# A change to a kernel

A Trainium2 kernel in raw Bass. Each change is traced through the code before it is run; then its result is given, and at the end why.

## The inputs

From the reference program:

~~~python
kernel_name = 'mk_hybrid_d1_jaxref_r8_0c2336'
~~~

The reference program's inputs, by name, type and shape:

~~~text
L0_attn_a_hidden_states: float32 [2, 512, 256]
L0_attn_a_Wq: float32 [256, 2048]
L0_attn_a_Wk: float32 [256, 2048]
L0_attn_a_Wv: float32 [256, 2048]
L0_attn_a_Ww: float32 [256, 2048]
L0_attn_a_cq: float32 [2048, 4]
L0_attn_a_ck: float32 [2048, 4]
L0_attn_a_cv: float32 [2048, 4]
L0_attn_a_Wf1: float32 [256, 128]
L0_attn_a_Wf2: float32 [128, 2048]
L0_attn_a_Wb: float32 [256, 16]
L0_attn_a_Wg1: float32 [256, 128]
L0_attn_a_Wg2: float32 [128, 2048]
L0_attn_a_bg2: float32 [2048]
L0_attn_a_norm_w: float32 [128]
L0_attn_a_Wo: float32 [2048, 256]
L0_attn_b_q_w: float32 [256, 256]
L0_attn_b_k_w: float32 [256, 256]
L0_attn_b_v_w: float32 [256, 256]
L0_attn_b_q_b: float32 [256]
L0_attn_b_k_b: float32 [256]
L0_attn_b_v_b: float32 [256]
L0_attn_b_out_w: float32 [256, 256]
L0_attn_b_out_b: float32 [256]
L0_ffn_wq: float32 [256, 2048]
L0_ffn_bq: float32 [2048]
L0_ffn_wk: float32 [256, 2048]
L0_ffn_bk: float32 [2048]
L0_ffn_wv: float32 [256, 2048]
L0_ffn_bv: float32 [2048]
L0_ffn_wo: float32 [2048, 256]
L0_ffn_bo: float32 [256]
L0_ffn_ln1_w: float32 [256]
L0_ffn_ln1_b: float32 [256]
L0_ffn_ln2_w: float32 [256]
L0_ffn_ln2_b: float32 [256]
L0_ffn_w_gate: float32 [256, 4]
L0_ffn_we1: float32 [4, 256, 256]
L0_ffn_be1: float32 [4, 256]
L0_ffn_we2: float32 [4, 256, 256]
L0_ffn_be2: float32 [4, 256]
~~~

## The kernel

This version passes the check below. Parts that the changes do not touch are left out, as marked.

~~~python
from contextlib import ExitStack
import numpy as np
import concourse.bass as bass
from concourse import mybir
F32 = mybir.dt.float32
U32 = mybir.dt.uint32
BF16 = mybir.dt.bfloat16
ALU = mybir.AluOpType
ACT = mybir.ActivationFunctionType
AX = mybir.AxisListType
P = 128
B, T, D = 2, 512, 256
NT = B * T // P
CH = T // P
DC = D // P
EPS = 1e-5
H = 16
HG = 4
NG = H // HG
LEVELS = 7
LOW = 5
QB = 32
SLOT_SCALE = float(P) ** -0.5
FH = 16
# ... lines 25 to 34 left out
    eye = np.eye(P, dtype=np.float32)
# ... lines 36 to 47 left out
    scale = np.float32(P ** -0.5)
# ... lines 49 to 70 left out
        self.eng, self.sem, self.base, self.total, self.n = eng, sem, at * total, total, 0
# ... lines 72 to 77 left out
class Core:
# ... lines 79 to 82 left out
        self.bank = [self.four[:, n] for n in range(4)]
        self.bank += [ctx.enter_context(nc.psum_tensor(f"bank{n}", [P, 512], F32)) for n in range(4, 8)]
        self.x = self.sb("x", [P, NT, D])
        self.xT = self.sb("xT", [P, DC, B * T])
        self.eye = self.sb("eye", [P, P])
# ... lines 88 to 100 left out
    def sb(self, name, shape, dt=F32, ctx=None):
        return (ctx or self.ctx).enter_context(self.nc.sbuf_tensor(name, shape, dt))
    def sem(self, name):
        self.sems.append(self.nc.alloc_semaphore(name))
        return self.sems[-1]
# ... lines 106 to 110 left out
def layer_norm(k, src, dst, turned, weight=None, bias=None, ready=None, loads=None):
# ... lines 112 to 114 left out
    before = k.norms_turned
# ... lines 116 to 185 left out
KINDS = ("w", "k", "v", "q")
UNITS = [(kind, b, h) for kind in KINDS for b in range(B) for h in range(HG)]
NU, NTURN = len(UNITS), 3 * B * HG
TURNS = [(c, what) for c in range(CH)
         for what in [("decayed", l) for l in range(1, LEVELS)] + [("decayed", LEVELS)] * (c < CH - 1)
         + ["scores", "slots"] + ["keys"] * (c < CH - 1)]
PRODUCTS = [(c, what) for c in range(CH)
# ... lines 193 to 207 left out
def slot_attention(k):
    nc, d = k.nc, k.d
    with ExitStack() as ctx:
        def sb(name, shape, dt=F32):
            return k.sb(name, shape, dt, ctx)
        sem = k.sem
        masks = sb("masks", [P, LOW * 64 + QB + LOW * QB // 2])
        low_f, low_g = sb("low_f", [P, B * T]), sb("low_g", [P, B * T])
        beta = sb("beta", [P, NT, H])
        taps = sb("taps", [P, 3, H, 4])
        beta_g, taps_g = sb("beta_g", [P, NT, HG]), sb("taps_g", [P, 3, HG, 4])
        nw = sb("nw", [P, 1])
        wring = [sb(f"wring{n}", [P, DC, HG * P]) for n in range(2)]
        wf2, wg2 = sb("wf2", [P, HG * P]), sb("wg2", [P, HG * P])
        bg2 = sb("bg2", [P, HG * P])
        wo = sb("wo_a", [P, HG, D])
        qT, kT, wT, gT = (sb(n, [P, B, HG, T]) for n in ("qT", "kT", "wT", "gT"))
        kv = sb("kv", [P, B, CH, HG, 2 * P])
        bw = sb("bw", [P, B, CH, HG, P])
        ss_w, rt_w = sb("ss_w", [P, NT, HG]), sb("rt_w", [P, NT, HG])
        ss_o, rt_o = sb("ss_o", [P, NT, HG]), sb("rt_o", [P, NT, HG])
        sums, nmax = sb("sums", [P, B, HG]), sb("nmax", [P, B, HG])
        work = sb("work", [P, WORK_WORDS])
        a_const = sem("a_const")
        low_made, low_kept = sem("low_made"), sem("low_kept")
        layer_norm(k, k.x, qT[:, 0].rearrange("p h t -> p (h t)").rearrange("p (t n) -> p t n", n=D), True)
        wlow = work[:, 0:2 * DC * P].rearrange("p (m c n) -> p m c n", m=2, c=DC)
        wb = work[:, 2 * DC * P:2 * DC * P + DC * H].rearrange("p (c n) -> p c n", c=DC)
        with nc.Block() as block:
            @block.sync
            def _(sp):
# ... lines 239 to 244 left out
                sp.dma_start(nw[:], d["norm_w"].rearrange("(p a) -> p a", a=1)).then_inc(a_const, 16)
            @block.tensor
            def _(pe):
# ... lines 248 to 255 left out
                for t in range(NT):
                    for c in range(DC):
                        last = nc.tensor.matmul(k.bank[4][:, t * H:(t + 1) * H], k.xT[:, c, t * P:(t + 1) * P],
                                                wb[:, c, :], start=(c == 0), stop=(c == DC - 1))
                last.then_inc(low_made, 1)
            @block.scalar
            def _(act):
                for m, low in enumerate((low_f, low_g)):
                    for half in range(2):
                        act.wait_ge(low_made, 2 * m + half + 1)
                        nc.scalar.activation(low[:, half * 512:half * 512 + 512], k.bank[2 * m + half][:],
                                             ACT.Copy).then_inc(low_kept, 1)
                act.wait_ge(low_made, 5)
# ... lines 269 to 281 stand in the diff
        used = [sem(f"used_{b}") for b in range(B)]
        paired = [sem(f"paired_{b}") for b in range(B)]
        masked = [sem(f"masked_{b}") for b in range(B)]
        assembled = [sem(f"assembled_{b}") for b in range(B)]
        zeroed = sem("zeroed")
        out_kept = [sem(f"out_kept_{b}") for b in range(B)]
        chain_w = [sem(f"chain_w_{b}") for b in range(B)]
        chain_v = [sem(f"chain_v_{b}") for b in range(B)]
        chain_s = [sem(f"chain_s_{b}") for b in range(B)]
        chain_e = sem("chain_e")
        scored = [sem(f"scored_{b}") for b in range(B)]
        maxed = [sem(f"maxed_{b}") for b in range(B)]
# ... lines 294 to 300 stand in the diff
        def part(words):
            at[0] += words
            assert at[0] <= WORK_WORDS
            return work[:, at[0] - words:at[0]]
        hv = "p (h n) -> p h n"
        at[0] = 0
        cbuf = [part(512) for _ in range(4)]
        vtmp = [part(512) for _ in range(2)]
        sq = part(CH * HG * P).rearrange("p (c h n) -> p c h n", c=CH, h=HG)
        at[0] = 0
        U = [part(512).rearrange(hv, h=HG) for _ in range(B)]
        UT = [[part(512).rearrange(hv, h=HG) for _ in range(2)] for _ in range(B)]
# ... lines 313 to 327 stand in the diff
        def blocks(b, l, c):
            if l == 0:
                return gT[:, b, :, c * P:(c + 1) * P]
            o = P - (P >> (l - 1))
            return EE[b][:, :, o:o + (P >> l)]
        def decay(b, l, c, half):
            e = blocks(b, l, c).rearrange("p h (b s) -> p h b s", s=2)[:, :, :, half:half + 1]
            return e.broadcast_to([P, HG, 64 >> l, 1 << l])
# ... lines 336 to 339 left out
        b3 = lambda n: n[:].rearrange("p (h n) -> p h n", h=HG)
# ... lines 341 to 354 left out
        def pair_tiles(b, c, l):
# ... lines 356 to 361 left out
            else:
                n = 1 << l
                for h in range(HG):
                    for o in range(0, P, 2 * n):
                        yield slice(o, o + n), slice(h * n, (h + 1) * n), u[:, h, o:o + n], r[:, h, o + n:o + 2 * n]
        with nc.Block() as block:
            @block.sync
            def _(sp):
                src = {"w": "Ww", "k": "Wk", "v": "Wv", "q": "Wq"}
                def load(kind, g):
# ... lines 372 to 446 stand in the diff
                            pe.wait_ge(used[b], g * len(PRODUCTS) + i - 1)
                        out = b3(rbank(b, c, what))
                        for h in range(HG):
                            lhsT, rhs = pairs(h)
                            last = nc.tensor.matmul(out[:, h], lhsT, rhs, start=True, stop=True)
                        last.then_inc(made[b], 1)
                    def pair_product(b, c, what, tiles):
                        i = PRODUCTS.index((c, what))
                        pe.wait_ge(used[b], g * len(PRODUCTS) + i - 1)
# ... lines 456 to 459 left out
                    def turn(b, c, what, src):
                        i = TURNS.index((c, what))
                        if i >= 1:
                            pe.wait_ge(kept[b], g * len(TURNS) + i)
# ... lines 464 to 497 left out
                    def outputs_step(n, b, c):
# ... lines 499 to 511 left out
                            pair_product(b, c, ("pair", l), pair_tiles(b, c, l))
# ... lines 513 to 523 left out
                        if n == LEVELS + 6 and c < CH - 1:
                            for half in range(2):
                                what = f"state {half}"
                                i = PRODUCTS.index((c, what))
                                pe.wait_ge(used[b], g * len(PRODUCTS) + i - 1)
                                for h in (2 * half, 2 * half + 1):
                                    last = nc.tensor.matmul(rbank(b, c, what)[:, (h % 2) * 256:(h % 2) * 256 + 256],
                                                            UT[b][LEVELS % 2][:, h], kv[:, b, c, h, :], start=True, stop=True)
                                last.then_inc(made[b], 1)
                    for s in range(SLOTS):
                        for n in range(STEPS):
                            if s < B * CH:
# ... lines 536 to 599 stand in the diff
                    def consume(b, c, what):
                        act.wait_ge(made[b], order(PRODUCTS, g, c, what))
                        if order(PRODUCTS, g, c, what) > 1:
                            act.wait_ge(used[b], order(PRODUCTS, g, c, what) - 1)
                    def copy_keys(b, c, l):
                        act.wait_ge(masked[b], g * CH * 8 + c * 8 + 1 + l)
                        before = slot_before(g, b, c)
                        if before:
                            act.wait_ge(made[before[1]], order(PRODUCTS, before[0], before[2], ("score", l)))
                        act.wait_ge(zeroed, 1)
                        n, src = 1 << l, b3(k.bank[4 * b + 3])
# ... lines 611 to 613 left out
                    def keep_pair(b, c, l):
                        consume(b, c, ("pair", l))
                        n, src = 1 << l, rbank(b, c, ("pair", l))
# ... lines 617 to 619 left out
                    def scores_step(n, b, c):
# ... lines 621 to 629 left out
                        if n == LEVELS + 5:
                            act.wait_ge(turned[b], order(TURNS, g, c, "scores"))
                            act.wait_ge(maxed[b], g * CH + c + 1)
                            for h in range(HG):
                                last = nc.scalar.activation(acc[b][:, h], b3(k.bank[4 * b])[:, h], ACT.Exp, bias=nmax[:, b, h:h + 1],
                                                            scale=SLOT_SCALE, accum_out=sums[:, b, h:h + 1])
                            last.then_inc(kept[b], 1)
                    def outputs_step(n, b, c):
# ... lines 638 to 646 left out
                        if n == LEVELS + 6 and c == 0:
                            for half in range(2):
                                consume(b, c, f"state {half}")
                                nc.scalar.activation(KV[b][:, 2 * half:2 * half + 2].rearrange("p h n -> p (h n)"),
                                                     rbank(b, c, f"state {half}")[:], ACT.Copy).then_inc(used[b], 1)
                        if n == LEVELS + 5:
                            act.wait_ge(paired[b], g * 2 * CH + 2 * c + 2)
                            out = b3(k.bank[4 * b + 3])
                            nc.scalar.activation(chunk(qT, b, c), out, ACT.Copy).then_inc(out_copied, 1)
                            act.wait_ge(out_copied, g * CH * B + c * B + b + 1)
                            for h in range(HG):
                                last = nc.scalar.activation(out[:, h], out[:, h], ACT.Square, accum_out=ss_o[:, b * CH + c, h:h + 1])
                            last.then_inc(out_kept[b], 1)
                    for s in range(SLOTS):
                        for n in range(STEPS):
                            if s < B * CH:
# ... lines 663 to 692 stand in the diff
                    def scores_step(n, b, c):
                        if n < LEVELS:
                            l = n
                            if l == 0 and c:
                                pool.wait_ge(paired[b], g * 2 * CH + 2 * c)
                            if l == LEVELS - 1 and c:
                                pool.wait_ge(used[b], order(PRODUCTS, g, c - 1, "state 1"))
                            eb = blocks(b, l, c).rearrange("p h (b s) -> p h b s", s=2)
                            ins = nc.gpsimd.tensor_tensor(blocks(b, l + 1, c), eb[:, :, :, 0], eb[:, :, :, 1], ALU.mult)
# ... lines 702 to 705 left out
                            if (c, l) in CHAIN_W:
                                src = U[b] if l else chunk(wT, b, c)
                                if l:
                                    pool.wait_ge(turned[b], order(TURNS, g, c, ("decayed", l)))
# ... lines 710 to 712 left out
                        if (c, 0, n - 3) in CHAIN_S:
# ... lines 714 to 716 left out
                            src = S[b] if l else chunk(gT, b, c)
# ... lines 718 to 720 left out
                    def outputs_step(n, b, c):
# ... lines 722 to 724 left out
                        if l >= 0 and (c, 1, l) in CHAIN_S:
                            pool.wait_ge(made[b], order(PRODUCTS, g, c, ("pair", l)))
# ... lines 727 to 732 left out
                                outputs_step(n, (s - 1) % B, (s - 1) // B)
                            if s < B * CH:
                                scores_step(n, s % B, s // B)
                    e.end()
# ... lines 737 to 743 stand in the diff
                    for i, (kind, b, h) in enumerate(UNITS):
# ... lines 745 to 772 stand in the diff
                        if l >= 2:
                            dve.wait_ge(made[b], order(PRODUCTS, g, c, ("score", l - 2)))
                        elif before:
                            dve.wait_ge(made[before[1]], order(PRODUCTS, before[0], before[2], ("score", LOW - 1 - l)))
                        src = halves(b3(k.bank[4 * b + 3]), l)[:, :, :, 1]
                        nc.vector.tensor_tensor(packed(AM[l % 2], l), src, mask(l), ALU.mult).then_inc(masked[b], 1)
                    def take(b, c, what):
                        dve.wait_ge(made[b], order(PRODUCTS, g, c, what))
                        return b3(rbank(b, c, what))
                    def scores_step(n, b, c):
                        if n == 0:
                            dve.wait_ge(paired[b], g * 2 * CH + 2 * c + 1)
                            nc.vector.tensor_tensor(DG, b3(k.bank[4 * b + 3]), eyes, ALU.mult).then_inc(masked[b], 1)
# ... lines 786 to 788 left out
                        if n == 2:
                            dve.wait_ge(used[b], order(PRODUCTS, g, c, "own score"))
                        if 3 <= n < LEVELS + 3:
# ... lines 792 to 794 left out
                            src = packed(take(b, c, ("score", l))[:, :, 0:64], l)
# ... lines 796 to 803 left out
                            ins = nc.vector.tensor_tensor(a, a, packed(tmp[:, :, 0:64], l), ALU.add)
# ... lines 805 to 809 left out
                        if n == LEVELS + 3 and c:
                            src = take(b, c, "state score")
# ... lines 812 to 820 left out
                    def outputs_step(n, b, c):
# ... lines 822 to 833 left out
                        if n == 4:
                            src = rbank(b, c, "own pair")[:, 0:HG * QB].rearrange(hv, h=HG)
# ... lines 836 to 846 left out
                        if 0 <= l < LOW:
# ... lines 848 to 852 left out
                            src = packed(rbank(b, c, ("pair", l))[:, 0:HG * QB // 2].rearrange(hv, h=HG), l)
                            nc.vector.copy_predicated(halves(PD[b], l)[:, :, :, 1], block_mask(l).bitcast(U32), src).then_inc(used[b], 1)
                        if n == LEVELS + 6 and 0 < c < CH - 1:
                            dve.wait_ge(paired[b], g * 2 * CH + 2 * c + 2)
                            if c == 1:
                                dve.wait_ge(used[b], order(PRODUCTS, g, 0, "state 1"))
                            for half in range(2):
                                dve.wait_ge(made[b], order(PRODUCTS, g, c, f"state {half}"))
                                dve.wait_ge(used[b], order(PRODUCTS, g, c, f"state {half}") - 1)
                                src = rbank(b, c, f"state {half}")[:].rearrange("p (h n) -> p h n", h=2)
                                for h in (2 * half, 2 * half + 1):
                                    ins = nc.vector.scalar_tensor_tensor(out=KV[b][:, h], in0=KV[b][:, h], scalar=blocks(b, LEVELS, c)[:, h],
                                                                         in1=src[:, h % 2], op0=ALU.mult, op1=ALU.add)
                                ins.then_inc(used[b], 1)
                    for s in range(SLOTS):
                        if s < B * CH:
                            scores_step(0, s % B, s // B)
                        for n in range(STEPS):
                            if s:
                                outputs_step(n, (s - 1) % B, (s - 1) // B)
# ... lines 873 to 907 stand in the diff
    nc, d = k.nc, k.d
    r = f"_{rep}"
    with ExitStack() as ctx:
        def sb(name, shape, dt=F32):
            return k.sb(name + r, shape, dt, ctx)
        def sem(name):
            return k.sem(name + r)
        HEADS = 4
# ... lines 916 to 924 left out
        wo = sb("wo", [P, FH, D])
# ... lines 926 to 979 left out
                    def load(head, n):
                        for m, name in enumerate(("f_wq", "f_wk", "f_wv")):
                            w = d[name].rearrange("(c p) (h n) -> h p c n", p=P, n=P)[bass.ds(head, 1)]
                            sp.dma_start(wqkv[n][:, m], w.rearrange("h p c n -> (h p) c n")).then_inc(q_in[n], 16)
# ... lines 984 to 993 left out
                    def project(g, u, m):
                        n, b = u // B % HEADS, u % B
                        if m == 0 and b == 0:
                            pe.wait_ge(q_in[n], (g + u // BODY) * 48 + 48)
                        if u:
                            pe.wait_ge((q_flat, k_roped)[m], g * BODY + u)
                        for c in range(DC):
                            last = nc.tensor.matmul(k.bank[(0, 7)[m]][:], wqkv[n][:, m, c, :], k.xT[:, c, b * T:(b + 1) * T],
                                                    start=(c == 0), stop=(c == DC - 1))
                        last.then_inc((q_made, k_made)[m], 1)
# ... lines 1004 to 1229 left out
                    def result(n, pairs):
                        if n >= 2:
                            pe.wait_ge(y_used, n - 1)
                        for i, (lhsT, rhs) in enumerate(pairs):
                            last = nc.tensor.matmul(k.bank[6 + n % 2][:, 0:D], lhsT, rhs, start=(i == 0), stop=(i == len(pairs) - 1))
                        last.then_inc(y_made, 1)
# ... lines 1236 to 1330 left out
        def sb(name, shape, dt=F32):
            return k.sb(name, shape, dt, ctx)
        sem = k.sem
# ... lines 1334 to 1362 left out
        zeroed, c_vmade, c_vkept, x_biased = (sem(f"c_{n}") for n in ("zeroed", "vmade", "vkept", "x_biased"))
# ... lines 1364 to 1374 left out
                def project(i):
                    j, m, b = parts[i]
                    if i >= 2:
                        pe.wait_ge(biased, i - 1)
                    for c in range(DC):
                        last = nc.tensor.matmul(k.bank[i % 2][:], wqk[m][:, c, j * P:(j + 1) * P], k.xT[:, c, b * T:(b + 1) * T],
                                                start=(c == 0), stop=(c == DC - 1))
                    last.then_inc(c_proj, 1)
# ... lines 1383 to 1590 left out
~~~

## The check

Each version is built for the chip and then run in the instruction-level simulator with its race detector on. The run must end, and the outputs must be finite and agree with the reference within bounds. A version can fail by a data race, a semaphore race, a deadlock, NaN or inf, wrong values, a read of memory that it has not written, or a refusal by the build. The simulator fills memory that was never written with NaN and refuses most reads of bytes that still belong to an earlier tile.

## Change 1, to the kernel above

~~~diff
--- before.py
+++ after.py
@@ -269,13 +269,14 @@
                 nc.scalar.activation(beta[:].rearrange("p t h -> p (t h)"), k.bank[4][:, 0:NT * H],
                                      ACT.Sigmoid).then_inc(low_kept, 1)
         w_in = [sem(f"w_in{n}") for n in range(2)]
-        rest_in = sem("rest_in")
+        rest_in, f_in = sem("rest_in"), sem("f_in")
         taps_ready = sem("taps_ready")
         projected, tapped, conved, silued = sem("projected"), sem("tapped"), sem("conved"), sem("silued")
         conv_chain = sem("conv_chain")
         turned1, kept1 = sem("turned1"), sem("kept1")
         gated = sem("gated")
-        squared, w_sums, w_root, w_scale, w_scaled = (sem(n) for n in ("squared", "w_sums", "w_root", "w_scale", "w_scaled"))
+        squared, w_sums, w_power, w_scale, w_scaled = (sem(n) for n in ("squared", "w_sums", "w_power", "w_scale", "w_scaled"))
+        gate_opened = sem("gate_opened")
         turned = [sem(f"turned_{b}") for b in range(B)]
         kept = [sem(f"kept_{b}") for b in range(B)]
         made = [sem(f"made_{b}") for b in range(B)]
@@ -294,7 +295,7 @@
         normed = [sem(f"normed_{b}") for b in range(B)]
         dve_chain = sem("dve_chain")
         out_copied = sem("out_copied")
-        o_var, o_root, o_rstd = sem("o_var"), sem("o_root"), sem("o_rstd")
+        o_var, o_power, o_rstd = sem("o_var"), sem("o_power"), sem("o_rstd")
         gate_made, gate_biased, gate_done = sem("gate_made"), sem("gate_biased"), sem("gate_done")
         y_ready, y_turned, y_kept, y_out, x_added = (sem(n) for n in ("y_ready", "y_turned", "y_kept", "y_out", "x_added"))
         at = [0]
@@ -313,15 +314,15 @@
         S = [part(512).rearrange(hv, h=HG) for _ in range(B)]
         acc = [part(512).rearrange(hv, h=HG) for _ in range(B)]
         EE = [part(512).rearrange(hv, h=HG) for _ in range(B)]
+        KV = [part(1024).rearrange(hv, h=HG) for _ in range(B)]
+        SK = [part(512).rearrange(hv, h=HG) for _ in range(B)]
         PT = [part(512).rearrange(hv, h=HG) for _ in range(B)]
         AM = [part(256).rearrange(hv, h=HG) for _ in range(2)]
         AH = {l: part(256).rearrange(hv, h=HG) for l in range(LOW, LEVELS)}
         DG = part(512).rearrange(hv, h=HG)
         PD = [part(HG * QB).rearrange(hv, h=HG) for _ in range(B)]
-        KV = [part(1024).rearrange(hv, h=HG) for _ in range(B)]
-        SK = [part(512).rearrange(hv, h=HG) for _ in range(B)]
         tmp = part(512).rearrange(hv, h=HG)
-        at[0] = 0
+        at[0] = 5120
         gt = [part(512) for _ in range(2)]
         y = [part(512).rearrange(hv, h=HG) for _ in range(2)]
         yT = [part(512).rearrange(hv, h=HG) for _ in range(2)]
@@ -372,75 +373,121 @@
                     n = KINDS.index(kind) % 2
                     w = d[src[kind]].rearrange("(c p) (g n) -> g p c n", p=P, n=HG * P)
                     sp.dma_start(wring[n][:], w[bass.ds(g, 1)].rearrange("g p c n -> (g p) c n")).then_inc(w_in[n], 16)
+                def decay_weights(g):
+                    sp.dma_start(wf2[:], d["Wf2"].rearrange("p (g n) -> p g n", n=HG * P)[:, bass.ds(g, 1)]
+                                 .rearrange("p g n -> p (g n)")).then_inc(f_in, 16)
                 def rest(g):
-                    sp.dma_start(wf2[:], d["Wf2"].rearrange("p (g n) -> p g n", n=HG * P)[:, bass.ds(g, 1)]
-                                 .rearrange("p g n -> p (g n)")).then_inc(rest_in, 16)
                     sp.dma_start(wg2[:], d["Wg2"].rearrange("p (g n) -> p g n", n=HG * P)[:, bass.ds(g, 1)]
                                  .rearrange("p g n -> p (g n)")).then_inc(rest_in, 16)
                     sp.dma_start(bg2[:], d["bg2"].rearrange("(g n) -> g n", n=HG * P)[bass.ds(g, 1)]
                                  .broadcast_to([P, HG * P])).then_inc(rest_in, 16)
                     sp.dma_start(wo[:], d["Wo"].rearrange("(g h p) n -> g p h n", p=P, h=HG)[bass.ds(g, 1)]
                                  .rearrange("g p h n -> (g p) h n")).then_inc(rest_in, 16)
-                def group(g, last):
+                load("w", 0)
+                load("k", 0)
+                decay_weights(0)
+                for g in range(NG):
+                    sp.wait_ge(projected, g * (NU + 8) + 8)
+                    load("v", g)
+                    sp.wait_ge(projected, g * (NU + 8) + 16)
+                    load("q", g)
+                    if g + 1 < NG:
+                        sp.wait_ge(projected, g * (NU + 8) + 24)
+                        load("w", g + 1)
                     sp.wait_ge(x_added, g * NT + 1)
                     rest(g)
-                    for n, kind in enumerate(("v", "q")):
-                        sp.wait_ge(projected, g * (NU + 8) + 8 * n + 8)
-                        load(kind, g)
-                    if not last:
-                        for n, kind in enumerate(("w", "k")):
-                            sp.wait_ge(projected, g * (NU + 8) + 8 * n + 24)
-                            load(kind, g + 1)
-                load("w", 0)
-                load("k", 0)
-                for g in range(NG - 1):
-                    group(g, False)
-                group(NG - 1, True)
+                    if g + 1 < NG:
+                        sp.wait_ge(projected, g * (NU + 8) + 32)
+                        load("k", g + 1)
+                        sp.wait_ge(projected, g * (NU + 8) + NU + 8)
+                        decay_weights(g + 1)
             @block.tensor
             def _(pe):
-                for g in range(NG):
-                    pe.wait_ge(x_added, g * NT + 1)
+                for g in range(NG + 1):
+                    def gate(t):
+                        if t:
+                            pe.wait_ge(gate_biased, (g - 1) * NT + t)
+                        else:
+                            pe.wait_ge(rest_in, g * 48)
+                        nc.tensor.matmul(k.bank[5][:], low_g[:, t * P:(t + 1) * P], wg2[:], start=True, stop=True).then_inc(gate_made, 1)
+                    def turn_y(t):
+                        pe.wait_ge(y_ready, (g - 1) * NT + t + 1)
+                        if t:
+                            pe.wait_ge(y_kept, (g - 1) * NT + t)
+                        for h in range(HG):
+                            last = nc.tensor.transpose(k.bank[6][:, h * P:(h + 1) * P], y[t % 2][:, h], k.eye[:])
+                        last.then_inc(y_turned, 1)
+                    def result(t):
+                        pe.wait_ge(y_kept, (g - 1) * NT + t + 1)
+                        pe.wait_ge(x_added, (g - 1) * NT + t + 1)
+                        for h in range(HG):
+                            last = nc.tensor.matmul(k.bank[7][:, 0:D], yT[t % 2][:, h], wo[:, h], start=(h == 0), stop=(h == HG - 1))
+                        last.then_inc(y_out, 1)
+                    def project(i):
+                        kind, b, h = UNITS[i]
+                        n = KINDS.index(kind)
+                        if i % 8 == 0:
+                            pe.wait_ge(w_in[n % 2], g * 32 + 16 * (n // 2) + 16)
+                        if i >= 3:
+                            pe.wait_ge(conved, g * NU + i - 2)
+                        for c in range(DC):
+                            last = nc.tensor.matmul(k.bank[i % 3][:], wring[n % 2][:, c, h * P:(h + 1) * P],
+                                                    k.xT[:, c, b * T:(b + 1) * T], start=(c == 0), stop=(c == DC - 1))
+                        last.then_inc(projected, 1)
+                    def decays(j):
+                        i, b, h = NU + j, j // HG, j % HG
+                        if j == 0:
+                            pe.wait_ge(f_in, g * 16 + 16)
+                        if j < 3:
+                            pe.wait_ge(conved, g * NU + i - 2)
+                        else:
+                            pe.wait_ge(gated, g * 8 + j - 2)
+                        nc.tensor.matmul(k.bank[i % 3][:], wf2[:, h * P:(h + 1) * P], low_f[:, b * T:(b + 1) * T],
+                                         start=True, stop=True).then_inc(projected, 1)
                     def turn_unit(i):
-                        kind, b, h = UNITS[i]
-                        src = {"w": wT[:, b, h], "k": kT[:, b, h], "v": vtmp[i % 2]}[kind]
-                        pe.wait_ge(silued, g * NU + i + 1)
+                        if i < NTURN:
+                            kind, b, h = UNITS[i]
+                            pe.wait_ge(silued, g * NU + i + 1)
+                        else:
+                            b, h = (i - NTURN) // HG, (i - NTURN) % HG
+                            if h == 0:
+                                pe.wait_ge(w_scaled, g * 2 + b + 1)
                         if i >= 2:
                             pe.wait_ge(kept1, g * 32 + i - 1)
                         for c in range(CH):
-                            last = nc.tensor.transpose(k.bank[4 + i % 2][:, c * P:(c + 1) * P],
-                                                       src[:, c * P:(c + 1) * P], k.eye[:])
+                            cols = slice(c * P, (c + 1) * P)
+                            src = bw[:, b, c, h, :] if i >= NTURN else {"w": wT[:, b, h], "k": kT[:, b, h], "v": vtmp[i % 2]}[kind][:, cols]
+                            last = nc.tensor.transpose(k.bank[3 + i % 2][:, cols], src, k.eye[:])
                         last.then_inc(turned1, 1)
-                    for i, (kind, b, h) in enumerate(UNITS):
-                        n = KINDS.index(kind)
-                        if i % 8 == 0:
-                            pe.wait_ge(w_in[n % 2], g * 32 + 16 * (n // 2) + 16)
-                        if i >= 4:
-                            pe.wait_ge(conved, g * NU + i - 3)
-                        for c in range(DC):
-                            last = nc.tensor.matmul(k.bank[i % 4][:], wring[n % 2][:, c, h * P:(h + 1) * P],
-                                                    k.xT[:, c, b * T:(b + 1) * T], start=(c == 0), stop=(c == DC - 1))
-                        last.then_inc(projected, 1)
-                        if 2 <= i < NTURN + 2:
+                    if g:
+                        for b in range(B):
+                            pe.wait_ge(out_kept[b], g * CH)
+                            pe.wait_ge(used[b], g * len(PRODUCTS))
+                            pe.wait_ge(kept[b], g * len(TURNS))
+                    if g == NG:
+                        gate(0)
+                        for t in range(NT):
+                            if t + 1 < NT:
+                                gate(t + 1)
+                            turn_y(t)
+                            result(t)
+                        break
+                    for i in range(NU + 8):
+                        if i < NU:
+                            project(i)
+                        else:
+                            decays(i - NU)
+                        if 2 <= i < NTURN + 8 + 2:
                             turn_unit(i - 2)
-                    pe.wait_ge(rest_in, g * 64 + 64)
-                    for i in range(8):
-                        b, h = i // HG, i % HG
-                        if i < 4:
-                            pe.wait_ge(conved, g * NU + NU - 3 + i)
-                        else:
-                            pe.wait_ge(gated, g * 8 + i - 3)
-                        nc.tensor.matmul(k.bank[i % 4][:], wf2[:, h * P:(h + 1) * P], low_f[:, b * T:(b + 1) * T],
-                                         start=True, stop=True).then_inc(projected, 1)
-                    for i in range(8):
-                        b, h = i // HG, i % HG
-                        if i % HG == 0:
-                            pe.wait_ge(w_scaled, g * 2 + b + 1)
-                        pe.wait_ge(kept1, g * 32 + NTURN + i - 1)
-                        for c in range(CH):
-                            last = nc.tensor.transpose(k.bank[4 + i % 2][:, c * P:(c + 1) * P], bw[:, b, c, h, :], k.eye[:])
-                        last.then_inc(turned1, 1)
+                        if g and i % 3 == 0 and 3 <= i < 3 * NT + 3:
+                            turn_y(i // 3 - 1)
+                        if g and i % 3 == 0 and i < 3 * NT:
+                            gate(i // 3)
+                        if g and i % 3 == 2 and 5 <= i < 3 * NT + 5:
+                            result((i - 5) // 3)
                     pe.wait_ge(kept1, g * 32 + 32)
                     pe.wait_ge(gated, g * 8 + 8)
+                    pe.wait_ge(x_added, g * NT + 1)
                     def product(b, c, what, pairs):
                         i = PRODUCTS.index((c, what))
                         if i >= 2:
@@ -536,64 +583,61 @@
                                 scores_step(n, s % B, s // B)
                             if s:
                                 outputs_step(n, (s - 1) % B, (s - 1) // B)
-                    def gate(t):
-                        if t >= 2:
-                            pe.wait_ge(gate_biased, g * NT + t - 1)
-                        nc.tensor.matmul(k.bank[t % 2][:], low_g[:, t * P:(t + 1) * P], wg2[:], start=True, stop=True)\
-                            .then_inc(gate_made, 1)
-                    for b in range(B):
-                        pe.wait_ge(out_kept[b], g * CH + CH)
-                    gate(0)
-                    for t in range(NT):
-                        if t + 1 < NT:
-                            gate(t + 1)
-                        pe.wait_ge(y_ready, g * NT + t + 1)
-                        if t >= 2:
-                            pe.wait_ge(y_kept, g * NT + t - 1)
-                        for h in range(HG):
-                            last = nc.tensor.transpose(k.bank[2 + t % 2][:, h * P:(h + 1) * P], y[t % 2][:, h], k.eye[:])
-                        last.then_inc(y_turned, 1)
-                        pe.wait_ge(y_kept, g * NT + t + 1)
-                        if t >= 2:
-                            pe.wait_ge(x_added, g * NT + t)
-                        for h in range(HG):
-                            last = nc.tensor.matmul(k.bank[4 + t % 2][:, 0:D], yT[t % 2][:, h], wo[:, h], start=(h == 0), stop=(h == HG - 1))
-                        last.then_inc(y_out, 1)
             @block.scalar
             def _(act):
-                for g in range(NG):
-                    dest = {"w": wT, "k": kT, "q": qT}
+                dest = {"w": wT, "k": kT, "q": qT}
+                for g in range(NG + 1):
+                    def open_gate(t):
+                        act.wait_ge(gate_biased, (g - 1) * NT + t + 1)
+                        nc.scalar.activation(gt[t % 2], gt[t % 2], ACT.Tanh, scale=0.5).then_inc(gate_opened, 1)
+                    def keep_y(t):
+                        act.wait_ge(y_turned, (g - 1) * NT + t + 1)
+                        if t >= 2:
+                            act.wait_ge(y_out, (g - 1) * NT + t - 1)
+                        nc.scalar.activation(yT[t % 2], b3(k.bank[6]), ACT.Copy, scale=nw[:]).then_inc(y_kept, 1)
                     def keep_turned(i):
-                        kind, b, h = UNITS[i]
                         act.wait_ge(turned1, g * 32 + i + 1)
-                        out = {"w": bw[:, b, :, h, :], "k": kv[:, b, :, h, 0:P], "v": kv[:, b, :, h, P:]}[kind]
-                        nc.scalar.activation(out, k.bank[4 + i % 2][:].rearrange("p (c n) -> p c n", c=CH), ACT.Copy).then_inc(kept1, 1)
+                        if i < NTURN:
+                            kind, b, h = UNITS[i]
+                            out = {"w": bw[:, b, :, h, :], "k": kv[:, b, :, h, 0:P], "v": kv[:, b, :, h, P:]}[kind]
+                        else:
+                            out = wT[:, (i - NTURN) // HG, (i - NTURN) % HG].rearrange("p (c n) -> p c n", c=CH)
+                        nc.scalar.activation(out, k.bank[3 + i % 2][:].rearrange("p (c n) -> p c n", c=CH), ACT.Copy).then_inc(kept1, 1)
+                    if g == NG:
+                        open_gate(0)
+                        for t in range(NT):
+                            if t + 1 < NT:
+                                open_gate(t + 1)
+                            keep_y(t)
+                        break
                     act.wait_ge(taps_ready, g + 1)
-                    for i in range(NU + 2):
+                    for i in range(NU + 8 + 3):
                         if i < NU:
                             kind, b, h = UNITS[i]
                             act.wait_ge(projected, g * (NU + 8) + i + 1)
                             if i >= 4:
                                 act.wait_ge(silued, g * NU + i - 3)
-                            nc.scalar.activation(cbuf[i % 4], k.bank[i % 4][:], ACT.Copy,
+                            nc.scalar.activation(cbuf[i % 4], k.bank[i % 3][:], ACT.Copy,
                                                  scale=taps_g[:, {"q": 0, "k": 1}.get(kind, 2), h, 3:4]).then_inc(tapped, 1)
                         if 1 <= i <= NU:
                             kind, b, h = UNITS[i - 1]
                             act.wait_ge(conved, g * NU + i)
                             if kind == "v" and i - 1 >= 18:
                                 act.wait_ge(turned1, g * 32 + i - 2)
+                            if kind == "q" and g and h == 0:
+                                act.wait_ge(y_ready, (g - 1) * NT + CH * (b + 1))
                             out = vtmp[(i - 1) % 2] if kind == "v" else dest[kind][:, b, h]
                             nc.scalar.activation(out, cbuf[(i - 1) % 4], ACT.Silu).then_inc(silued, 1)
-                        if 3 <= i < NTURN + 3:
+                        if NU < i <= NU + 8:
+                            j = i - NU - 1
+                            act.wait_ge(projected, g * (NU + 8) + NU + j + 1)
+                            nc.scalar.activation(gT[:, j // HG, j % HG], k.bank[(NU + j) % 3][:], ACT.Sigmoid).then_inc(gated, 1)
+                        if 3 <= i < NTURN + 8 + 3:
                             keep_turned(i - 3)
-                    act.wait_ge(w_sums, g * 3 + 3)
-                    nc.scalar.activation(rt_w[:], ss_w[:], ACT.Sqrt).then_inc(w_root, 1)
-                    for i in range(8):
-                        act.wait_ge(projected, g * (NU + 8) + NU + i + 1)
-                        nc.scalar.activation(gT[:, i // HG, i % HG], k.bank[i % 4][:], ACT.Sigmoid).then_inc(gated, 1)
-                    for i in range(8):
-                        act.wait_ge(turned1, g * 32 + NTURN + i + 1)
-                        nc.scalar.activation(wT[:, i // HG, i % HG], k.bank[4 + i % 2][:], ACT.Copy).then_inc(kept1, 1)
+                        if g and i % 3 == 1 and i < 3 * NT:
+                            open_gate(i // 3)
+                        if g and i % 3 == 1 and 4 <= i < 3 * NT + 4:
+                            keep_y(i // 3 - 1)
                     def keep(b, c, what, out):
                         act.wait_ge(turned[b], order(TURNS, g, c, what))
                         nc.scalar.activation(out, b3(k.bank[4 * b]), ACT.Copy).then_inc(kept[b], 1)
@@ -663,30 +707,29 @@
                                 scores_step(n, s % B, s // B)
                             if s:
                                 outputs_step(n, (s - 1) % B, (s - 1) // B)
-                    act.wait_ge(o_var, g + 1)
-                    nc.scalar.activation(rt_o[:], rt_o[:], ACT.Sqrt).then_inc(o_root, 1)
-                    def gate(t):
-                        act.wait_ge(gate_biased, g * NT + t + 1)
-                        nc.scalar.activation(gt[t % 2], gt[t % 2], ACT.Sigmoid).then_inc(gate_done, 1)
-                    gate(0)
-                    for t in range(NT):
-                        if t + 1 < NT:
-                            gate(t + 1)
-                        act.wait_ge(y_turned, g * NT + t + 1)
-                        if t >= 2:
-                            act.wait_ge(y_out, g * NT + t - 1)
-                        nc.scalar.activation(yT[t % 2], b3(k.bank[2 + t % 2]), ACT.Copy, scale=nw[:]).then_inc(y_kept, 1)
             @block.gpsimd
             def _(pool):
                 for tile in (*PT, *AH.values()):
                     last = nc.gpsimd.memset(tile, 0.0)
                 last.then_inc(zeroed, 1)
-                for g in range(NG):
-                    pool.wait_ge(kept1, g * 32 + 8)
+                for g in range(NG + 1):
+                    if g:
+                        for b in range(B):
+                            pool.wait_ge(out_kept[b], g * CH)
+                        nc.gpsimd.tensor_scalar(rt_o[:], ss_o[:], 1.0 / P, EPS, ALU.mult, ALU.add).then_inc(o_var, 1)
+                        pool.wait_ge(o_var, g)
+                        nc.gpsimd.tensor_scalar(rt_o[:], rt_o[:], -0.5, None, ALU.pow).then_inc(o_rstd, 1)
+                    if g == NG:
+                        break
                     for b in range(B):
+                        pool.wait_ge(kept1, g * 32 + HG * b + HG)
                         if b:
-                            pool.wait_ge(w_sums, g * 3 + 1)
+                            pool.wait_ge(w_sums, g * 2 + 1)
                         nc.gpsimd.tensor_tensor(sq, bw[:, b], bw[:, b], ALU.mult).then_inc(squared, 1)
+                    pool.wait_ge(w_sums, g * 2 + 2)
+                    nc.gpsimd.tensor_scalar(rt_w[:], ss_w[:], 1e-6, -0.5, ALU.add, ALU.pow).then_inc(w_power, 1)
+                    pool.wait_ge(w_power, g + 1)
+                    nc.gpsimd.tensor_tensor(rt_w[:], rt_w[:], beta_g[:], ALU.mult).then_inc(w_scale, 1)
                     pool.wait_ge(gated, g * 8 + 8)
                     pool.wait_ge(kept1, g * 32 + 32)
                     e = Chain(pool, chain_e, g, B * CH * LEVELS)
@@ -737,7 +780,37 @@
             @block.vector
             def _(dve):
                 dve.sem_inc(x_added, 1)
-                for g in range(NG):
+                for g in range(NG + 1):
+                    def bias(t):
+                        dve.wait_ge(gate_made, (g - 1) * NT + t + 1)
+                        if t == 0:
+                            dve.wait_ge(rest_in, g * 48)
+                        nc.vector.tensor_tensor(gt[t % 2], k.bank[5][:], bg2[:], ALU.add).then_inc(gate_biased, 1)
+                    def scale_y(t):
+                        dve.wait_ge(gate_opened, (g - 1) * NT + t + 1)
+                        nc.vector.tensor_scalar(gt[t % 2], gt[t % 2], 0.5, 0.5, ALU.mult, ALU.add).then_inc(gate_done, 1)
+                        dve.wait_ge(gate_done, (g - 1) * NT + t + 1)
+                        dve.wait_ge(o_rstd, g)
+                        if t >= 2:
+                            dve.wait_ge(y_turned, (g - 1) * NT + t - 1)
+                        for h in range(HG):
+                            o = qT[:, t // CH, h, (t % CH) * P:(t % CH + 1) * P]
+                            last = nc.vector.scalar_tensor_tensor(out=y[t % 2][:, h], in0=o, scalar=rt_o[:, t, h:h + 1],
+                                                                  in1=gt[t % 2][:, h * P:(h + 1) * P], op0=ALU.mult, op1=ALU.mult)
+                        last.then_inc(y_ready, 1)
+                    def add(t):
+                        dve.wait_ge(y_out, (g - 1) * NT + t + 1)
+                        nc.vector.tensor_tensor(k.x[:, t], k.x[:, t], k.bank[7][:, 0:D], ALU.add).then_inc(x_added, 1)
+                    if g == NG:
+                        bias(0)
+                        for t in range(NT):
+                            scale_y(t)
+                            if t + 1 < NT:
+                                bias(t + 1)
+                            if t:
+                                add(t - 1)
+                        add(NT - 1)
+                        break
                     nc.vector.tensor_copy(beta_g[:], beta[:, :, bass.ds(g * HG, HG)])
                     nc.vector.tensor_copy(taps_g[:], taps[:, :, bass.ds(g * HG, HG), :]).then_inc(taps_ready, 1)
                     ch = Chain(dve, conv_chain, g, 2 * NU)
@@ -745,28 +818,29 @@
                         dve.wait_ge(tapped, g * NU + i + 1)
                         for j in (2, 1, 0):
                             s = 3 - j
-                            ins = nc.vector.scalar_tensor_tensor(out=cbuf[i % 4][:, s:], in0=k.bank[i % 4][:, 0:T - s],
+                            ins = nc.vector.scalar_tensor_tensor(out=cbuf[i % 4][:, s:], in0=k.bank[i % 3][:, 0:T - s],
                                                                  scalar=taps_g[:, {"q": 0, "k": 1}.get(kind, 2), h, j:j + 1],
                                                                  in1=cbuf[i % 4][:, s:], op0=ALU.mult, op1=ALU.add)
                             if j:
                                 ch.then(ins)
                             else:
                                 ins.then_inc(conved, 1)
-                        if i == 20 or i == 26:
-                            b = (i - 20) // 6
+                        if i in (13, 16):
+                            b = (i - 13) // 3
                             dve.wait_ge(squared, g * 2 + b + 1)
                             nc.vector.tensor_reduce(ss_w[:, b * CH:(b + 1) * CH], sq, AX.X, ALU.add).then_inc(w_sums, 1)
+                        if i in (22, 25):
+                            b = (i - 22) // 3
+                            dve.wait_ge(w_scale, g + 1)
+                            sc = rt_w[:, b * CH:(b + 1) * CH].unsqueeze(3).broadcast_to([P, CH, HG, P])
+                            nc.vector.tensor_tensor(bw[:, b], bw[:, b], sc, ALU.mult).then_inc(w_scaled, 1)
+                        if g and i % 3 == 0 and 6 <= i < 3 * NT + 6:
+                            add(i // 3 - 2)
+                        if g and i % 3 == 0 and i < 3 * NT:
+                            bias(i // 3)
+                        if g and i % 3 == 2 and i < 3 * NT:
+                            scale_y(i // 3)
                     ch.end()
-                    dve.wait_ge(w_sums, g * 3 + 2)
-                    nc.vector.tensor_scalar(ss_w[:], ss_w[:], 1e-6, None, ALU.add).then_inc(w_sums, 1)
-                    dve.wait_ge(w_root, g + 1)
-                    nc.vector.reciprocal(rt_w[:], rt_w[:]).then_inc(w_scale, 1)
-                    dve.wait_ge(w_scale, g * 2 + 1)
-                    nc.vector.tensor_tensor(rt_w[:], rt_w[:], beta_g[:], ALU.mult).then_inc(w_scale, 1)
-                    dve.wait_ge(w_scale, g * 2 + 2)
-                    for b in range(B):
-                        sc = rt_w[:, b * CH:(b + 1) * CH].unsqueeze(3).broadcast_to([P, CH, HG, P])
-                        nc.vector.tensor_tensor(bw[:, b], bw[:, b], sc, ALU.mult).then_inc(w_scaled, 1)
                     ch = Chain(dve, dve_chain, g, DVE_CHAIN)
                     def mask_level(b, c, l):
                         before = slot_before(g, b, c)
@@ -873,35 +947,6 @@
                             if s < B * CH and n:
                                 scores_step(n, s % B, s // B)
                     ch.end()
-                    for b in range(B):
-                        dve.wait_ge(out_kept[b], g * CH + CH)
-                    nc.vector.tensor_scalar(rt_o[:], ss_o[:], 1.0 / P, EPS, ALU.mult, ALU.add).then_inc(o_var, 1)
-                    dve.wait_ge(o_root, g + 1)
-                    nc.vector.reciprocal(rt_o[:], rt_o[:]).then_inc(o_rstd, 1)
-                    dve.wait_ge(o_rstd, g + 1)
-                    def bias(t):
-                        dve.wait_ge(gate_made, g * NT + t + 1)
-                        if t == 0:
-                            dve.wait_ge(rest_in, g * 64 + 64)
-                        nc.vector.tensor_tensor(gt[t % 2], k.bank[t % 2][:], bg2[:], ALU.add).then_inc(gate_biased, 1)
-                    def add(t):
-                        dve.wait_ge(y_out, g * NT + t + 1)
-                        nc.vector.tensor_tensor(k.x[:, t], k.x[:, t], k.bank[4 + t % 2][:, 0:D], ALU.add).then_inc(x_added, 1)
-                    bias(0)
-                    for t in range(NT):
-                        dve.wait_ge(gate_done, g * NT + t + 1)
-                        if t >= 2:
-                            dve.wait_ge(y_turned, g * NT + t - 1)
-                        for h in range(HG):
-                            o = qT[:, t // CH, h, (t % CH) * P:(t % CH + 1) * P]
-                            last = nc.vector.scalar_tensor_tensor(out=y[t % 2][:, h], in0=o, scalar=rt_o[:, t, h:h + 1],
-                                                                  in1=gt[t % 2][:, h * P:(h + 1) * P], op0=ALU.mult, op1=ALU.mult)
-                        last.then_inc(y_ready, 1)
-                        if t + 1 < NT:
-                            bias(t + 1)
-                        if t:
-                            add(t - 1)
-                    add(NT - 1)
 WORK_WORDS = 12544
 DVE_CHAIN = B * (CH * LEVELS - 1) + 2 * B * CH
 def expert_block(k, rep):
~~~

### Trace

1. The diff, in order.
- Semaphores: `f_in` and `gate_opened` are new. `w_root` and `o_root` become `w_power` and `o_power`.
- `work` layout: `KV` and `SK` move before `PT`. The tail tiles `gt`, `y`, `yT` start at word 5120.
- SP: `wf2` gets its own semaphore, `rest` drops to three DMAs (48), and the load order changes.
- PE: the output tail of group g-1 is woven into the projections of group g. Banks are 0-2 projections, 3-4 transposes, 5 gate, 6 y transpose, 7 result.
- ACT: Tanh replaces the gate Sigmoid, both Sqrts go, and decays, turns and tail are interleaved.
- Pool: computes `rt_o` and `rt_w` by `ALU.pow` and multiplies by `beta_g`.
- DVE: tail interleaved, `bw` scaled at i=22 and 25, sums at i=13 and 16.

2. Layout in words. U 0-1024, UT 1024-3072, S 3072-4096, acc 4096-5120, EE 5120-6144, KV 6144-8192, SK 8192-9216, PT 9216-10240, AM to 10752, AH to 11264, DG to 11776, PD to 12032, tmp to 12544. The total equals `WORK_WORDS = 12544`. Phase 1 has cbuf 0-2048, vtmp to 3072, sq to 5120. The tail has gt 5120-6144, y to 7168, yT to 8192. So gt lies on EE and y/yT on KV, all disjoint from phase 1. The once-zeroed PT and AH are hit by neither.

3. Are EE and KV still in use when the tail writes them? The first gt write is `bias(0)` behind `gate_made`. PE issues that gate after `out_kept[b] >= g*CH`, `used[b] >= g*len(PRODUCTS)` and `kept[b] >= g*len(TURNS)`. PE and ACT users of KV, and DVE readers of EE and KV, are behind these. Pool's level-7 write of the last chunk has no printed reader, so its order rests on later Pool work that PE consumes (CHAIN_W, CHAIN_S); those lines are left out. No printed line shows it unordered. For KV, y and yT are written still later.

4. Does phase 2 of g overwrite a live tail tile? Pool writes EE after only `gated >= g*8+8` and `kept1`, not `x_added`. The last gt reader is `scale_y(7)` at DVE i=23, which raises y_ready to g*8. ACT waits for that at q, b=1, h=0 (`(g-1)*NT + CH*2`) before any Sigmoid that increments `gated`. EE is closed. KV is written in phase 2 from PE products, and PE first waits `x_added >= g*NT+1`: one initial increment plus eight adds per group, so all results are finished.

5. SP counts. w_in[0] carries w(g) then v(g), waited at g*32+16 and g*32+32. w_in[1] carries k then q likewise. v is loaded after 8 projections, q after 16, w(g+1) after 24, k(g+1) after 32, so each ring slot has been consumed. `f_in` reaches g*16+16, and wf2 is refilled only after projection g*40+40. `rest(g)` follows `x_added >= g*NT+1`, after the waits on `rest_in >= g*48`, so increments and waits do not mix. At g=NG the wait is 192, from four calls of 48. SP's x_added wait in group g needs only loads already issued, since add(7) happens at i=27. It makes no cycle.

6. Bank reuse. `project(i)` waits conved i-2, so unit i-3 is done in bank i%3. Decays j=0,1,2 wait conved 30, 31, 32; from j=3 on, gated j-2. Transposes use bank 3+i%2 and wait kept1 i-1, so unit i-2 is evacuated. Gate waits gate_biased t, turn_y waits y_kept t, and result waits x_added for t adds. Two engines do not share a bank unordered.

7. Does the interleave deadlock? For general t:
- gate(t) at PE 3t; bias(t) at DVE 3t; open_gate(t) at ACT 3t+1; scale_y(t) at DVE 3t+2.
- turn_y(t) at PE 3t+3; keep_y(t) at ACT 3t+4; result(t) at PE 3t+5; add(t) at DVE 3t+6.

PE at 3t needs conved 3t-2 and silued 3t-1, both from earlier iterations. DVE at 3t needs add(t-2), whose result was PE 3t-1. Last trips: gate 7 at 21, scale_y at 23, turn_y at 24, keep_y at 25, result at 26, add at 27; each range includes its t=7. The order closes.

8. Weight-scale path. Pool squares b=0 at kept1 4 (ACT i=6) and b=1 at kept1 8 (ACT i=10), and DVE sums at 13 and 16. Pool then waits w_sums g*2+2 and makes w_scale, which DVE needs at 22. PE `turn_unit(24)` at i=26 waits w_scaled g*2+1 from DVE 22; `turn_unit(28)` at i=30 waits +2 from DVE 25. Pool's earlier `out_kept` waits come from finished ACT work. No cycle.

9. Pool reads `beta_g`, formerly read by DVE. The DVE copy precedes its `w_sums` increments, and VectorE is strict FIFO by the Trainium skill's page "TensorE: Matmul & The Clock Gate". The next copy of beta_g follows a DVE wait on w_scale. The two rt_o operations are separated by `pool.wait_ge(o_var, g)`, and rt_w by w_power. The skill's GPSIMD page forbids PSUM operands, and all of these are SBUF. Whether Pool takes `pow` the Trainium skill does not say; no line refuses it.

10. qT. ACT overwrites it at units 24 and 28 after y_ready +4 and +8, which are the tiles `t // CH` equal to 0 and 1. DVE reads of the previous output follow `o_rstd`, which followed both `out_kept` waits. yT reuse waits y_out t-1. For gt reuse, gate(t) follows turn_y(t-1), which waits y_ready t, so scale_y(t-2) is finished before bias(t).

11. Values. 0.5*tanh(0.5x)+0.5 equals sigmoid(x). (ss+1e-6)^-0.5 and (ss/P+EPS)^-0.5 equal the removed sqrt and reciprocal, with positive bases. `gate_done` separates the DVE affine from its read. For i≥24 `keep_turned` writes wT from bw, as the removed loop did; PE read the old wT by turn 7.

12. Drain at g=NG. PE does gate(t+1), turn_y(t), result(t). DVE does scale_y(t), bias(t+1), add(t-1). ACT does open_gate(t+1), keep_y(t). gate(t+1) needs bias(t), done before; result(t) needs add(t-1), which needs result(t-1). bias(t+1) reuses gt of t-1 after turn_y(t-1) saw its y_ready. All eight trips close.

13. No fault is found. The riskiest new access is gt on EE. Pool's rewrite is closed by `act.wait_ge(y_ready, (g - 1) * NT + CH * (b + 1))` ahead of `gated`. DVE's first write is closed by PE's `used`, `kept` and `out_kept` waits, apart from the Pool level-7 write that rests on left-out lines. A pass is expected, with that race and Pool `pow` as the residual risks.

Verdict before the run: it passes the check (chance of passing: 80 in 100).

### Result

The version was refused by the build.

~~~text
AssertionError: tensor_scalar on nc.gpsimd: op0=add and op1=pow must each be one of bypass, add, subtract, mult, max, min, is_equal, is_gt, is_ge, is_le, is_lt, the Pool engine's TENSOR_SCALAR op set (neuron-cc: NCC_IXCG966 "Instruction engine check failed (Pool)"; a bit-vector op pair is a Vector-engine-only form there, NCC_IBIR766). not_equal and the bit-vector ops run on nc.vector.tensor_scalar; divide, pow, mod and abs_max on neither engine's tensor_scalar
  line 1633, in kernel: build(nc, d, out)
  line 1608, in build: slot_attention(k)
  line 710, in slot_attention: @block.gpsimd
  line 730, in _: nc.gpsimd.tensor_scalar(rt_w[:], ss_w[:], 1e-6, -0.5, ALU.add, ALU.pow).then_inc(w_power, 1)
~~~

## Trying a fix

The build refuses `op1=pow` on `nc.gpsimd` at line 730, the `rt_w` instruction with `ALU.add, ALU.pow`. Change 1 introduced it when it moved the inverse roots to Pool; step 9 left this legality open. The message also says that neither engine's `tensor_scalar` has `pow`, so moving the instruction to DVE cannot help. The `rt_o` instruction with `-0.5, None, ALU.pow` has the same slip; the build meets `rt_w` first because group 0 skips `if g:`. A repair can supply both inverse roots from operations the kernel already uses: Pool adds, ACT takes `Sqrt`, DVE takes `reciprocal`. Each handover needs a wait, placed inside the interleaved loops so that Pool's product with `beta_g` precedes DVE unit 22.

~~~diff
--- before.py
+++ after.py
@@ -604,4 +604,7 @@
                             out = wT[:, (i - NTURN) // HG, (i - NTURN) % HG].rearrange("p (c n) -> p c n", c=CH)
                         nc.scalar.activation(out, k.bank[3 + i % 2][:].rearrange("p (c n) -> p c n", c=CH), ACT.Copy).then_inc(kept1, 1)
+                    if g:
+                        act.wait_ge(o_var, g)
+                        nc.scalar.activation(rt_o[:], rt_o[:], ACT.Sqrt).then_inc(o_power, 1)
                     if g == NG:
                         open_gate(0)
@@ -629,4 +632,7 @@
                             out = vtmp[(i - 1) % 2] if kind == "v" else dest[kind][:, b, h]
                             nc.scalar.activation(out, cbuf[(i - 1) % 4], ACT.Silu).then_inc(silued, 1)
+                        if i == 19:
+                            act.wait_ge(w_power, g * 3 + 1)
+                            nc.scalar.activation(rt_w[:], rt_w[:], ACT.Sqrt).then_inc(w_power, 1)
                         if NU < i <= NU + 8:
                             j = i - NU - 1
@@ -718,6 +724,4 @@
                             pool.wait_ge(out_kept[b], g * CH)
                         nc.gpsimd.tensor_scalar(rt_o[:], ss_o[:], 1.0 / P, EPS, ALU.mult, ALU.add).then_inc(o_var, 1)
-                        pool.wait_ge(o_var, g)
-                        nc.gpsimd.tensor_scalar(rt_o[:], rt_o[:], -0.5, None, ALU.pow).then_inc(o_rstd, 1)
                     if g == NG:
                         break
@@ -728,6 +732,6 @@
                         nc.gpsimd.tensor_tensor(sq, bw[:, b], bw[:, b], ALU.mult).then_inc(squared, 1)
                     pool.wait_ge(w_sums, g * 2 + 2)
-                    nc.gpsimd.tensor_scalar(rt_w[:], ss_w[:], 1e-6, -0.5, ALU.add, ALU.pow).then_inc(w_power, 1)
-                    pool.wait_ge(w_power, g + 1)
+                    nc.gpsimd.tensor_scalar(rt_w[:], ss_w[:], 1e-6, None, ALU.add).then_inc(w_power, 1)
+                    pool.wait_ge(w_power, g * 3 + 3)
                     nc.gpsimd.tensor_tensor(rt_w[:], rt_w[:], beta_g[:], ALU.mult).then_inc(w_scale, 1)
                     pool.wait_ge(gated, g * 8 + 8)
@@ -802,4 +806,7 @@
                         dve.wait_ge(y_out, (g - 1) * NT + t + 1)
                         nc.vector.tensor_tensor(k.x[:, t], k.x[:, t], k.bank[7][:, 0:D], ALU.add).then_inc(x_added, 1)
+                    if g:
+                        dve.wait_ge(o_power, g)
+                        nc.vector.reciprocal(rt_o[:], rt_o[:]).then_inc(o_rstd, 1)
                     if g == NG:
                         bias(0)
@@ -830,4 +837,7 @@
                             dve.wait_ge(squared, g * 2 + b + 1)
                             nc.vector.tensor_reduce(ss_w[:, b * CH:(b + 1) * CH], sq, AX.X, ALU.add).then_inc(w_sums, 1)
+                        if i == 20:
+                            dve.wait_ge(w_power, g * 3 + 2)
+                            nc.vector.reciprocal(rt_w[:], rt_w[:]).then_inc(w_power, 1)
                         if i in (22, 25):
                             b = (i - 22) // 3
~~~

No printed `pow` remains. `w_power` rises three times per group, by Pool, ACT and DVE in turn, each increment behind the previous one. DVE sums at 16, ACT roots at 19, DVE inverts at 20 and scales at 22, so the order closes. The `o_var`, `o_power`, `o_rstd` chain also puts `bias(0)` behind Pool's work on `EE`. The main remaining risk is a race or deadlock in the large interleave that the refusal hid. Chance of passing: 77 in 100.

The patched version passed the check.

The run confirms that the patched version builds and passes the check; it was not run on a chip. The patch cures the fault and keeps the interleave, but gives up part of the change: both `ACT.Sqrt` calls return, with two DVE reciprocals. ACT and DVE now also stand at the start of each later group until Pool's `o_var`, though `rt_o` is first read by `scale_y(0)` at i=2; its root and reciprocal could likely go nearer to that. With DVE's wait past `bias(0)`, the order of that write after Pool's last work on `EE` would rest on left-out lines again.

## Why change 1 failed

The deciding rule comes from the build's own message: an operation of a Pool `tensor_scalar` has to belong to the set listed for that instruction, and a power is outside it. Before the change the roots were safe because they took another path: `nc.scalar.activation` with `ACT.Sqrt`, then `nc.vector.reciprocal`, so no power was asked of any `tensor_scalar`. The patched version takes that path again for the roots alone, which cures the fault for the check.

On a chip. The build refuses this version, so no program exists and nothing reaches a chip.

The trace in hindsight. Step 9 went wrong. It reached the deciding operation, found that "no line refuses it", and let that absence stand as a pass; step 13 kept it only as a residual risk. What was assumed is that an op in `ALU` is accepted by every instruction form. The printed diff gave a reason for doubt: the removed code took the root by `ACT.Sqrt` and `nc.vector.reciprocal`, and no unchanged printed line uses `ALU.pow`, so no passing line shown vouched for it.

Step 9's appeal to PSUM operands could not clear the op either: where the operands lie says nothing of which operations an instruction form takes. Step 11 checked the algebra of the power but not its legality. The order that steps 7 and 8 traced holds in the patched version, with the root at ACT i=19 and the reciprocal at DVE i=20 placed inside it, and the run showed no second fault.

To carry over. When a change moves arithmetic to Pool or brings in an ALU op that no passing line uses, check that op against the set allowed for that exact instruction form and engine. Here `pow` is refused in `tensor_scalar`, on Pool and on Vector alike.
